# A change to a kernel

A Trainium2 kernel in raw Bass. Each change is traced through the code before it is run; then its result is given, and at the end why.

## The inputs

The reference program's inputs, by name, type and shape:

~~~text
x: float32 [3125, 256]
src: int32 [50000]
dst: int32 [50000]
edge_weight: float32 [50000]
L0_gnn_eps: float32 []
L0_gnn_W1: float32 [256, 512]
L0_gnn_b1: float32 [512]
L0_gnn_g1: float32 [512]
L0_gnn_beta1: float32 [512]
L0_gnn_W2: float32 [512, 1024]
L0_gnn_b2: float32 [1024]
L0_gnn_g2: float32 [1024]
L0_gnn_beta2: float32 [1024]
L0_gnn_W3: float32 [1024, 512]
L0_gnn_b3: float32 [512]
L0_gnn_g3: float32 [512]
L0_gnn_beta3: float32 [512]
L0_gnn_W4: float32 [512, 256]
L0_gnn_b4: float32 [256]
L0_ffn_router_w1: float32 [256, 128]
L0_ffn_router_b1: float32 [128]
L0_ffn_router_w2: float32 [128, 6]
L0_ffn_router_b2: float32 [6]
L0_ffn_expert_w1: float32 [6, 256, 256]
L0_ffn_expert_b1: float32 [6, 256]
L0_ffn_expert_w2: float32 [6, 256, 256]
L0_ffn_expert_b2: float32 [6, 256]
L0_ffn_expert_w3: float32 [6, 256, 256]
L0_ffn_expert_b3: float32 [6, 256]
L1_gnn_kernel: float32 [256, 256]
L1_gnn_bias: float32 [256]
L1_ffn_attention_mask: float32 [8, 1, 1, 128]
L1_ffn_wr: float32 [256, 1]
L1_ffn_br: float32 [1]
L1_ffn_w1: float32 [256, 1024]
L1_ffn_b1: float32 [1024]
L1_ffn_w2: float32 [1024, 256]
L1_ffn_b2: float32 [256]
L2_gnn_W1l: float32 [512, 256]
L2_gnn_b1: float32 [512]
L2_gnn_W1r: float32 [512, 256]
L2_gnn_W2l: float32 [256, 512]
L2_gnn_b2: float32 [256]
L2_gnn_W2r: float32 [256, 512]
L2_ffn_W_gat: float32 [256, 16]
L2_ffn_att_src: float32 [4, 4]
L2_ffn_att_dst: float32 [4, 4]
L2_ffn_b_gat: float32 [16]
L2_ffn_ln_gamma: float32 [16]
L2_ffn_ln_beta: float32 [16]
L2_ffn_W1: float32 [4, 256, 512]
L2_ffn_b1: float32 [4, 512]
L2_ffn_W2: float32 [4, 512, 256]
L2_ffn_b2: float32 [4, 256]
L2_ffn_edge_index: int32 [2, 32768]
L3_gnn_W: float32 [256, 256]
L3_gnn_b: float32 [256]
L3_ffn_gate_w: float32 [256, 16]
L3_ffn_gate_b: float32 [16]
L3_ffn_w1: float32 [16, 256, 512]
L3_ffn_b1: float32 [16, 512]
L3_ffn_w2: float32 [16, 512, 256]
L3_ffn_b2: float32 [16, 256]
L3_ffn_gamma: float32 [256]
L3_ffn_beta: float32 [256]
~~~

## The kernel

This version passes the check below. Parts that the changes do not touch are left out, as marked.

~~~python
from contextlib import ExitStack
import numpy as np
import concourse.bass as bass
import concourse.mybir as mybir
F32 = mybir.dt.float32
I32 = mybir.dt.int32
U32 = mybir.dt.uint32
U16 = mybir.dt.uint16
BF16 = mybir.dt.bfloat16
ALU = mybir.AluOpType
ACT = mybir.ActivationFunctionType
AX = mybir.AxisListType
N = 3125
P = 125
NT = N // P
D = 256
DK = D // 128
LANES = 128
# ... lines 19 to 34 left out
CHUNKS = [(c * CHUNK, min(CHUNK, N - c * CHUNK)) for c in range(FULL + 1)]
# ... lines 36 to 47 left out
SLOT = 5 * CHUNK
CELLS = N * NT
DUMP = P * CELLS
assert E_FULL == ET - 2 and 0 < E_TAIL < LANES
assert DUMP + ET * LANES <= LANES * CELLS < 2 ** 24
# ... lines 53 to 55 left out
Y_AT = 0
ACC_AT = Y_AT + NT * D
LATER_AT = ACC_AT + NT * D
WEIGHTS_AT = LATER_AT + 2304
YT_AT = WEIGHTS_AT + 4096
X_AT = YT_AT + DK * N
TMP_AT = X_AT + NT * D
ARENA = X_AT + 8 * N
REC_AT = ARENA - 2 * TG
EARLY_AT = REC_AT
ROW_AT = REC_AT - N
class Steps:
    def __init__(self, eng, sem):
        self.eng, self.sem, self.n, self.turn = eng, sem, 0, 0
# ... lines 70 to 112 left out
    def sem(self, name):
        self.sems.append(self.nc.alloc_semaphore(f"{self.name}_{name}"))
        return self.sems[-1]
# ... lines 116 to 119 left out
class Arena:
    def __init__(self, tensor, at, end=ARENA):
        self.t, self.at, self.end = tensor, at, end
    def take(self, *shape, rows=LANES, dtype=None):
        words = int(np.prod(shape))
        assert self.at + words <= self.end, (self.at, words, self.end)
        v = self.t[0:rows, self.at:self.at + words]
        self.at += words
        if dtype is not None:
            v = v.bitcast(dtype)
        if len(shape) == 2:
            v = v.rearrange("p (a b) -> p a b", a=shape[0])
        elif len(shape) == 3:
            v = v.rearrange("p (a b c) -> p a b c", a=shape[0], b=shape[1])
        return v
# ... lines 135 to 138 left out
def constants(nc, ctx, arena):
    def sb(name, shape):
        return ctx.enter_context(nc.sbuf_tensor(name, shape, F32))[:, :]
    a = Arena(arena, 0)
    c = {
        "ident": sb("ident", [LANES, LANES]),
        "ones": sb("ones", [LANES, LANES]),
        "before": sb("before", [LANES, LANES]),
        "after": sb("after", [LANES, LANES]),
        "zeros": arena[:, YT_AT:YT_AT + CLEARS],
        "lane": sb("lane", [LANES, LANES]),
        "reach": sb("nodes_reach", [P, NT]),
# ... lines 151 to 157 left out
    with Phase(nc, "const") as ph:
# ... lines 159 to 179 left out
        def _(dve):
            dve.wait_ge(s, 6)
            dve.tensor_copy(c["lane"], c["lane_i"])
            dve.tensor_copy(c["reach"], c["reach_i"]).then_inc(counted, 1)
# ... lines 184 to 186 left out
            dve.tensor_scalar_mul(c["reach"], c["reach"], float(SOURCES))
# ... lines 188 to 200 left out
        self.loaded, self.numbered, self.sent = sems("loaded"), sems("numbered"), sems("sent")
        self.step, self.totalled, self.summed = sems("step"), sems("totalled"), sems("summed")
        self.at = [0] * len(DIGITS)
# ... lines 204 to 217 left out
        for to, of in zip((self.rec[0].bitcast(I32), self.slot[0]), self.given):
# ... lines 219 to 261 left out
        for at in range(0, n, g):
# ... lines 263 to 298 left out
        self.at[k] = end
# ... lines 300 to 304 left out
class NumberingInSum:
    def __init__(self, order, k, first, prefix, each):
        self.order, self.k, self.first, self.at, self.each = order, k, first, prefix, each
# ... lines 308 to 315 left out
    def on_vector(self, dve, step):
# ... lines 317 to 329 left out
        if step == len(CELL_STEPS) - 1:
# ... lines 331 to 341 left out
        for _ in self.order.totals(dve, self.st, self.k):
# ... lines 343 to 345 left out
        for _ in range(self.pieces):
# ... lines 347 to 357 left out
class Reach:
    def __init__(self, nc, ctx, c, order, a, lanes_first, ends, w):
        self.c, self.order, self.lanes_first, self.ends, self.given = c, order, lanes_first, ends, w
        at = a.at
        self.compared = a.take(NT, LANES, rows=P)
        a.at = at
        self.found = a.take(NT, TG, rows=P)
        a.at = at
# ... lines 366 to 369 left out
        self.keep, self.apart = a.take(TG), a.take(TG)
# ... lines 371 to 382 left out
        self.loaded, self.copied, self.weights = (ph.sem(s) for s in ("edges_loaded", "firsts_copied", "attention_loaded"))
        self.lanes_loaded, self.asked = (ph.sem(s) for s in ("firsts_loaded", "lanes_found"))
        self.ready, self.step, self.guarded = ph.sem("ends_ready"), ph.sem("reach_step"), ph.sem("guard_set")
# ... lines 386 to 433 left out
    def lanes_of(self, dve, st):
        dve.wait_ge(self.lanes_loaded, 16)
        st.then(dve.tensor_tensor(self.compared, across(self.lanes, NT), over(self.c["reach"], LANES), ALU.is_lt))
# ... lines 437 to 440 left out
    def segments(self, dve, st):
# ... lines 442 to 445 left out
        st.done(tt(self.keep, key, self.key[:, 0:TG], ALU.is_equal))
# ... lines 447 to 450 left out
        st.then(dve.tensor_copy(self.carried, self.keep[:, 0:1]))
        st.then(dve.memset(self.keep[:, 0:1], 0.0))
        st.done(ts(self.apart, self.keep, -1.0, BIG, ALU.add, ALU.mult))
# ... lines 454 to 460 left out
    def ends_of(self, dve, st, part):
        dve.wait_ge(self.fetched, 16 * NT)
        for t in range(9 * part, min(9 * part + 9, NT)):
            st.done(dve.tensor_scalar(self.found[:, t, :], self.found[:, t, :], self.c["reach"][:, t:t + 1], None,
# ... lines 465 to 472 left out
class Edges:
    def __init__(self, keep, a, small):
        self.idx_w = keep.take(ET, dtype=I32)
        self.val_w = keep.take(ET)
# ... lines 477 to 483 left out
def clear_cells(act, table, sem, zeros, before=None):
    view = table.rearrange("(p f) o -> p (f o)", p=LANES)
    width = zeros.shape[1]
    for i, at in enumerate(range(0, CELLS, width)):
        n = min(width, CELLS - at)
# ... lines 489 to 491 left out
def edge_cells(nc, name, c, a, edges, src, dst, weight, clear, order):
# ... lines 493 to 496 left out
    with Phase(nc, name) as ph:
        step, loaded, blank, numbered = (ph.sem(s) for s in ("dve_step", "edges_loaded", "pads_blank", "dumps_numbered"))
# ... lines 499 to 516 left out
        def _(dve):
# ... lines 518 to 530 left out
            def cells(to, within, bucket):
# ... lines 532 to 535 left out
                st.then(stt(to, within, float(CELLS), key, ALU.mult, ALU.add))
# ... lines 537 to 550 left out
            cells(edges.idx_f, s_within, s_bucket)
            st.then(dve.tensor_copy(key, spare))
            cells(edges.idx_wf, d_within, d_bucket)
# ... lines 554 to 570 left out
        self.at, self.used, self.ready = 0, [0] * len(tables), None
# ... lines 572 to 576 left out
    def run(self, ph, pool, windows=None, between=None):
# ... lines 578 to 593 left out
        self.at = end
# ... lines 595 to 598 left out
def merge_equal(nc, name, c, a, edges, chain, windows, clear):
    eq = a.take(2, WIN * (WIN + 1) * LANES // 2).bitcast(BF16)
    eq_own = a.take(2, WIN * LANES // 2).bitcast(BF16).rearrange("p h (t f) -> p h t f", f=LANES)
    before = a.take(LANES // 2).bitcast(BF16)
# ... lines 603 to 606 left out
    with Phase(nc, name) as ph:
        turned, compared, own, summed, step, set_, taken = (
            ph.sem(s) for s in ("cells_turned", "compared", "own_ready", "equal_summed", "dve_step", "marks_set",
# ... lines 610 to 620 left out
        def _(pe):
# ... lines 622 to 632 left out
            for b, windows in enumerate(batches):
                if b >= 2:
                    pe.wait_ge(taken, b - 1)
                for w in windows:
                    pe.wait_ge(own, w + 1)
# ... lines 638 to 649 left out
        def _(dve):
# ... lines 651 to 654 left out
            dve.tensor_copy(before, c["before"]).then_inc(set_, 1)
            dve.wait_ge(set_, 3)
            def compare(w):
# ... lines 658 to 665 left out
                tt(eq_own[:, h, :, :], diagonal, across(before, WIN), ALU.mult).then_inc(own, 1)
# ... lines 667 to 686 left out
def degrees(nc, name, c, a, edges, degree, chain, clear, cleared, blank, guards):
# ... lines 688 to 690 left out
    with Phase(nc, name) as ph:
        step, ready, used, blanked = (ph.sem(x) for x in ("dve_step", "group_ready", "group_used", "tables_blanked"))
# ... lines 693 to 697 left out
        def _(act):
            each = (WINDOWS - first - 4) * CLEARS / CELLS
# ... lines 700 to 733 left out
                                         start=(first and h == 0 and j == 0), stop=(final and h == 1 and j == GROUP - 1))
                    last.then_inc(used, 1)
            turn(0, first=True)
            with pe.Fori(1, turns - 1) as i:
                turn(i)
            turn(turns - 1, final=True)
def cell_steps():
    for n, (_, cols) in enumerate(CHUNKS):
        each = SLOT // cols if cols == CHUNK else -(-NT // 2)
        for s in range(0, NT, each):
            yield n, s, min(each, NT - s), n * CHUNK * NT + s * cols, cols
CELL_STEPS = list(cell_steps())
# ... lines 746 to 755 stand in the diff
        cells = a.take(n_f, SLOT)
    else:
        cells = a.take(n_raw, SLOT)
    views = [t.rearrange("(p f) o -> p (f o)", p=LANES) for t in tables]
    eye = None if own is None else a.take(P, rows=P)
    with Phase(nc, name) as ph:
# ... lines 762 to 767 stand in the diff
            ps = ph.psum("sum", [LANES, 2, 4, 512])
        if aside is not None:
            aside.begin(ph, ps, features is not None)
# ... lines 771 to 776 stand in the diff
                sp.dma_start(bias[0], bias[1].unsqueeze(0).to_broadcast([P, D])).then_inc(loaded, 16)
            for k, (_, _, blocks, at, cols) in enumerate(CELL_STEPS):
                n = blocks * cols
                if k >= n_raw:
                    sp.wait_ge(converted if counts else used, k - n_raw + 1)
# ... lines 782 to 787 stand in the diff
                h = n % 2
                if counts:
                    pe.wait_ge(converted, k + 1)
                    now = cells[:, k % n_f, :]
                else:
                    pe.wait_ge(arrived[k % n_raw], 16 * (k // n_raw) + 16)
                    now = cells[:, k % n_raw, :]
                if first == 0 and n >= 2:
                    pe.wait_ge(copied, DK * (n - 1) if features is not None else tiles[n - 2][-1] + 1)
                if aside is not None:
                    aside.on_tensor(pe, k)
                for s in range(first, first + blocks):
                    at = (s - first) * cols
                    start, stop = s == 0, s == NT - 1
                    if features is not None:
# ... lines 803 to 810 left out
                if first == 0 and own is not None:
                    if n == 0:
                        pe.wait_ge(eye_ready, 1)
# ... lines 814 to 820 left out
        def _(act):
            if aside is not None:
                aside.on_scalar(act, nc)
            if features is None or scale is not None:
                return
            for n, (at, cols) in enumerate(CHUNKS):
                sums_done(act, n)
                for m in range(DK):
                    act.copy(features[:, m, at:at + cols], ps[:, n % 2, m, 0:cols]).then_inc(copied, 1)
        @block.vector
        def _(dve):
            st = Steps(dve, step)
            if own is not None:
                st.then(dve.tensor_scalar_add(own, own, 1.0))
                dve.tensor_scalar_mul(eye, c["ident"][0:P, 0:P], own[:, 0:1]).then_inc(eye_ready, 1)
            def sums(n):
                at, cols = CHUNKS[n]
                sums_done(dve, n)
                if scale is not None:
                    for m in range(DK):
                        dve.tensor_tensor(features[:, m, at:at + cols], ps[:, n % 2, m, 0:cols], scale[:, at:at + cols],
                                          ALU.mult).then_inc(copied, 1)
                elif into is not None:
                    for j, t in enumerate(tiles[n]):
                        of, x = ps[0:P, n % 2, j, 0:D], into[:, t, :]
                        if inverse is None:
                            dve.tensor_tensor(x, x, of, ALU.add).then_inc(copied, 1)
                        else:
                            dve.scalar_tensor_tensor(x, of, inverse[:, t:t + 1], x, ALU.mult, ALU.add).then_inc(copied, 1)
                    if stats is not None:
                        for t in tiles[n]:
                            dve.wait_ge(copied, t + 1)
                            st.done(dve.bn_stats(stats[:, t, :], into[:, t, :]))
            if bias is not None:
                dve.wait_ge(loaded, 16)
                st.then(dve.tensor_tensor(into, into, across(bias[0], NT), ALU.add))
            after = {CHUNK_END[n] + 2: n for n in range(len(CHUNKS))}
            for k, (n, _, blocks, _, cols) in enumerate(CELL_STEPS):
                if counts:
# ... lines 860 to 865 stand in the diff
                if k in after:
                    sums(after[k])
                if aside is not None:
                    aside.on_vector(dve, k)
            for n in range(len(CHUNKS)):
                if CHUNK_END[n] + 2 >= len(CELL_STEPS):
                    sums(n)
OUT_BANKS = 4
def quads():
    return [(t, min(4, NT - t)) for t in range(0, NT, 4)]
def flat(ap):
    return ap.rearrange("p a b -> p (a b)")
def to_features(nc, name, c, arena, y, yt, prepare, table=None, loads=(), roots=None, beside=None, later=(), arrived=(),
                combine=None, product=None, product_table=None):
    with Phase(nc, name) as ph:
        loaded = ph.sem("loaded")
        step = ph.sem("dve_step")
# ... lines 883 to 888 left out
        weights, multiplied, taken = (ph.sem(s) for s in ("weights_loaded", "multiplied", "products_taken"))
# ... lines 890 to 892 left out
        beside_work(ph, block, beside)
# ... lines 894 to 943 left out
        def _(pe):
            if yt is None:
# ... lines 946 to 956 left out
            def multiply(q, first, n):
                w = product[0]
                pe.wait_ge(copied, DK * q + DK)
                for t in range(first, first + n):
                    if t >= 4:
                        pe.wait_ge(taken, t - 3)
                    for k in range(DK):
                        last = pe.matmul(ps[0:P, 4 + t % 4, 0:w.shape[2]], yt[:, k, t * P:(t + 1) * P], w[:, k, :],
# ... lines 965 to 977 left out
        def _(act):
            def root(t, n):
                act.activation(roots[:, t:t + n], roots[:, t:t + n], ACT.Sqrt).then_inc(rooted, 1)
            def copy(q, t, n):
                for k in range(DK):
                    u = DK * q + k
                    act.wait_ge(transposed, u + 1)
                    act.copy(yt[:, k, t * P:(t + n) * P], ps[:, u % banks, 0:n * P]).then_inc(copied, 1)
# ... lines 986 to 988 left out
            for q, (t, n) in enumerate(quads()):
                if combine is not None:
                    act.wait_ge(asked, q + 1)
                    root(t, n)
                    if q and yt is not None:
                        copy(q - 1, *quads()[q - 1])
                elif yt is not None:
                    copy(q, t, n)
            if combine is not None and yt is not None:
# ... lines 998 to 1000 left out
def row_statistics(dve, st, x, stats, mean, root, spare, tiles=range(NT), before=None, known=False):
    for t in tiles:
        if before is not None:
            before(t)
        if not known:
            st.done(dve.bn_stats(stats[:, t, :], x[:, t, :]))
# ... lines 1007 to 1009 left out
    stats, mean, root, spare = stats[:, lo:hi, :], mean[:, lo:hi], root[:, lo:hi], spare[:, lo:hi]
    st.then(dve.tensor_tensor(mean, stats[:, :, 1], stats[:, :, 4], ALU.add))
    st.then(dve.tensor_scalar_mul(mean, mean, 0.5))
    st.then(dve.tensor_tensor(spare, stats[:, :, 1], mean, ALU.subtract))
    st.then(dve.tensor_tensor(spare, spare, spare, ALU.mult))
    st.then(dve.tensor_tensor(root, stats[:, :, 2], stats[:, :, 5], ALU.add))
    st.then(dve.scalar_tensor_tensor(root, root, 1.0 / (2 * half), spare, ALU.mult, ALU.add))
    return dve.tensor_scalar_add(root, root, EPS)
def layer_norm(nc, name, c, arena, x, y, yt, table=None, loads=(), beside=None, plus=None, later=(), arrived=(),
               combine=None, a=None, product=None, product_table=None, known=None):
    a = a or Arena(arena, TMP_AT)
    stats = a.take(NT, 6, rows=P) if known is None else known
    mean, root, spare = (a.take(NT, rows=P) for _ in range(3))
    def prepare(dve, st, quad_ready, asked, rooted, take=None):
        def add(t):
            xt, acc = x[:, t, :], plus[0][:, t, :]
            if plus[1] is None:
                st.then(dve.tensor_tensor(xt, xt, acc, ALU.add))
            else:
                st.then(dve.scalar_tensor_tensor(xt, acc, plus[1][:, t:t + 1], xt, ALU.mult, ALU.add))
# ... lines 1030 to 1034 left out
        if combine is None:
            row_statistics(dve, st, x, stats, mean, root, spare, before=plus and add, known=known is not None)\
# ... lines 1037 to 1051 left out
        for q, (first, n) in enumerate(quads()):
            row_statistics(dve, st, x, stats, mean, root, spare, range(first, first + n),
# ... lines 1054 to 1062 left out
    to_features(nc, name, c, arena, y, yt, prepare, table, loads, roots=root, beside=beside,
                later=later, arrived=arrived, combine=combine, product=product, product_table=product_table)
ELU_RING = 12
class NormElu:
    def __init__(self, a, ph, h, stats, gamma, beta):
        m = self.m = h.shape[1]
        self.h, self.stats, self.gamma, self.beta = h, stats, gamma, beta
        self.mv = a.take(m, 2)
        self.g, self.b, self.scale, self.shift = (a.take(m) for _ in range(4))
        self.e = a.take(ELU_RING, CHUNK)
        self.loaded, self.step, self.asked, self.rooted, self.scaled, self.exp_done, self.split, self.lowered, self.done = (
            ph.sem(s) for s in ("norm_loaded", "norm_step", "root_asked", "root_ready", "scale_ready", "exp_done",
                                "split_ready", "exp_lowered", "elu_done"))
# ... lines 1076 to 1079 left out
    def dve_scale(self, dve):
        st = Steps(dve, self.step)
        for f in range(self.m):
            st.done(dve.bn_aggr(self.mv[:, f, :], self.stats[:, f, :]))
        st.all()
        dve.tensor_scalar_add(self.scale, self.mv[:, :, 1], EPS).then_inc(self.asked, 1)
        dve.wait_ge(self.rooted, 1)
        st.then(dve.reciprocal(self.scale, self.scale))
        dve.wait_ge(self.loaded, 32)
        st.then(dve.tensor_tensor(self.scale, self.scale, self.g, ALU.mult))
        st.then(dve.tensor_tensor(self.shift, self.mv[:, :, 0], self.scale, ALU.mult))
        dve.tensor_tensor(self.shift, self.b, self.shift, ALU.subtract).then_inc(self.scaled, 1)
    def act_scale(self, act):
        act.wait_ge(self.asked, 1)
        act.activation(self.scale, self.scale, ACT.Sqrt).then_inc(self.rooted, 1)
        act.wait_ge(self.scaled, 1)
    def act_chunk(self, act, n):
        at, cols = CHUNKS[n]
        for f in range(self.m):
# ... lines 1099 to 1101 left out
            act.activation(self.e[:, u % ELU_RING, 0:cols], self.h[:, f, at:at + cols], ACT.Exp,
                           bias=self.shift[:, f:f + 1], scale=self.scale[:, f:f + 1]).then_inc(self.exp_done, 1)
        for f in range(self.m):
            act.wait_ge(self.exp_done, n * self.m + f + 1)
            act.activation(self.h[:, f, at:at + cols], self.h[:, f, at:at + cols], ACT.Relu,
                           bias=self.shift[:, f:f + 1], scale=self.scale[:, f:f + 1]).then_inc(self.split, 1)
    def dve_chunk(self, dve, n):
        at, cols = CHUNKS[n]
# ... lines 1110 to 1128 left out
def dense(nc, name, products, bias, out, func, stats=None, beside=None, norm=None):
    m = out.shape[1]
    with Phase(nc, name) as ph:
        loaded = ph.sem("weights_loaded")
# ... lines 1133 to 1137 left out
        beside_work(ph, block, beside)
# ... lines 1139 to 1173 left out
        def _(dve):
            if elu is not None:
                elu.dve_scale(dve)
            def measure(n):
                at, cols = CHUNKS[n]
                if stats is None:
                    return
                for fo in range(m):
                    dve.wait_ge(free, n * m + fo + 1)
                    dve.bn_stats(stats[:, fo, n * 6:n * 6 + 6], out[:, fo, at:at + cols])
            ahead(elu, lambda n: elu.dve_chunk(dve, n), measure)
def project(nc, name, ht, w, w_dram, out, bias=None, add=False, table=None, arrives={}, later=(), beside=None,
            norm=None):
    with Phase(nc, name) as ph:
        loaded = ph.sem("loaded")
        multiplied = ph.sem("multiplied")
        added = ph.sem("added")
        step = ph.sem("dve_step")
# ... lines 1192 to 1194 left out
        beside_work(ph, block, beside)
# ... lines 1196 to 1259 left out
def send_to_experts(nc, name, c, a, y, one, two, slots, expert_of, table, numbering=None):
# ... lines 1261 to 1271 left out
    before = a.take(LANES)
    with Phase(nc, name) as ph:
        step, counted, ready, set_ = (ph.sem(x) for x in ("dve_step", "counted", "slots_ready", "constants_set"))
# ... lines 1275 to 1338 left out
def run_experts(nc, name, c, a, table, expert_of, hidden, last, out_table, func, beside=None, numbering=None):
    e, _, f = hidden[0][0].shape
# ... lines 1341 to 1355 left out
    with Phase(nc, name) as ph:
# ... lines 1357 to 1371 left out
        beside_work(ph, block, beside)
# ... lines 1373 to 1537 left out
def last_norm(nc, name, a, combine, x, y, gamma, beta, out):
    stats = a.take(NT, 6, rows=P)
    mean, root, spare = (a.take(NT, rows=P) for _ in range(3))
    g, b = a.take(D, rows=P), a.take(D, rows=P)
    with Phase(nc, name) as ph:
        loaded, step, asked, rooted, ready, stored = (
            ph.sem(s) for s in ("loaded", "dve_step", "root_asked", "root_ready", "quad_ready", "stored"))
# ... lines 1545 to 1547 left out
        def _(dve):
# ... lines 1549 to 1561 left out
            for q, (first, n) in enumerate(quads()):
                row_statistics(dve, st, y, stats, mean, root, spare, range(first, first + n),
# ... lines 1564 to 1582 left out
def best_two(dve, st, c, scores, tmp, asked, answered):
    e = scores.shape[2]
    rank, one, two, rest, m1, m2, exp, total = tmp
# ... lines 1586 to 1604 left out
def router(nc, name, c, a, src_t, w_dram, b_dram, scores, softmax=False, picks=None, plus=None, beside=None):
# ... lines 1606 to 1610 left out
    with Phase(nc, name) as ph:
        loaded = ph.sem("loaded")
        multiplied = ph.sem("multiplied")
        step = ph.sem("dve_step")
# ... lines 1615 to 1621 left out
        beside_work(ph, block, beside)
# ... lines 1623 to 1660 left out
def gated_half(nc, name, c, a, weights, yt, x, y, z, w, chosen, func, beside=None, stats=None):
# ... lines 1662 to 1667 left out
    own, rank, gate = (a.take(NT, rows=P) for _ in range(3))
# ... lines 1669 to 1672 left out
    with Phase(nc, name) as ph:
        routed, loaded, loaded_last, b_loaded = (ph.sem(s) for s in ("router_loaded", "weights_loaded", "last_loaded",
                                                                     "last_bias_loaded"))
        scored, row_ready = ph.sem("rows_scored"), ph.sem("row_ready")
        multiplied, written, summed, kept = (ph.sem(s) for s in ("multiplied", "hidden_written", "outputs_summed",
                                                                 "outputs_kept"))
        step = ph.sem("dve_step")
# ... lines 1680 to 1682 left out
        beside_work(ph, block, beside)
# ... lines 1684 to 1700 left out
        def _(pe):
            pe.wait_ge(routed, 32)
            for n, (at, cols) in enumerate(CHUNKS):
                if n >= 4:
                    pe.wait_ge(row_ready, n - 3)
                for k in range(DK):
                    last = pe.matmul(ps_h[0:P, n % 4, 0:cols], wr[:, k:k + 1].to_broadcast([LANES, P]),
                                     yt[:, k, at:at + cols], start=(k == 0), stop=(k == DK - 1))
                last.then_inc(scored, 1)
            def outputs(n):
                at, cols = CHUNKS[n]
                pe.wait_ge(written, units * n + units)
                for t in range(4 * n, 4 * n + cols // P):
                    if t >= 4:
                        pe.wait_ge(kept, t - 3)
# ... lines 1716 to 1720 left out
            for n, (at, cols) in enumerate(CHUNKS):
                for m in range(units):
# ... lines 1723 to 1727 left out
                    for k in range(DK):
                        last = pe.matmul(ps_h[:, u % 4, 0:cols], w1[:, k, m * LANES:(m + 1) * LANES],
                                         yt[:, k, at:at + cols], start=(k == 0), stop=(k == DK - 1))
# ... lines 1731 to 1737 left out
        def _(act):
# ... lines 1739 to 1744 left out
            def keep(n):
                for t in range(4 * n, 4 * n + CHUNKS[n][1] // P):
                    act.wait_ge(summed, t + 1)
                    act.copy(z[:, t, :], ps_o[0:P, t % 4, 0:D]).then_inc(kept, 1)
            for n, (at, cols) in enumerate(CHUNKS):
# ... lines 1750 to 1755 left out
                if n:
                    keep(n - 1)
            keep(n)
        @block.vector
        def _(dve):
# ... lines 1761 to 1766 left out
            st.then(dve.tensor_reduce(own, spare.rearrange("p (t q) -> p t q", t=NT), AX.X, ALU.add))
            for t in range(NT):
                mine, lo, hi = own[:, t:t + 1], t * P, (t + 1) * P
# ... lines 1770 to 1774 left out
                st.then(dve.scalar_tensor_tensor(spare[:, lo:hi], row[:, lo:hi], mine, c["after"][0:P, 0:P],
                                                 ALU.is_equal, ALU.mult, accum_out=part[:, 2, t:t + 1]))
            st.then(dve.tensor_tensor(rank, part[:, 0, :], part[:, 1, :], ALU.add))
            st.then(dve.tensor_tensor(rank, rank, part[:, 2, :], ALU.add))
            st.then(dve.scalar_tensor_tensor(gate, rank, float(chosen), own, ALU.is_lt, ALU.mult))
            dve.wait_ge(b_loaded, 16)
            for t in range(NT):
                dve.wait_ge(kept, t + 1)
                st.then(dve.tensor_tensor(z[:, t, :], z[:, t, :], b2, ALU.add))
                st.then(dve.scalar_tensor_tensor(x[:, t, :], z[:, t, :], gate[:, t:t + 1], x[:, t, :], ALU.mult, ALU.add))
                st.done(dve.bn_stats(stats[:, t, :], x[:, t, :]))
# ... lines 1786 to 1788 left out
ROW = HEADS * GE + HEADS
# ... lines 1790 to 1792 left out
def attention_scores(nc, ctx, name, c, arena, reach, node, w, picks, src_table, starts_table, sums_table):
    a = Arena(arena, TMP_AT, REC_AT)
# ... lines 1795 to 1800 left out
    scale = a.take(2, LANES, rows=ROW)
    carry = a.take(2, ROW)
    share = a.take(2, ROW)
    edge, weight, a_dst = reach.edge, reach.weight, reach.a_dst
    head = lambda v: v.rearrange("p t (h g) -> p t h g", h=HEADS)
    by_head = lambda v: v.rearrange("p (h g) -> p h g", h=HEADS)
    def edge_sums():
        with Phase(nc, name + "_sums") as ph:
# ... lines 1809 to 1816 left out
            step = ph.sem("dve_step")
# ... lines 1818 to 1822 left out
            def _(sp):
                with nc.allow_non_contiguous_dma(reason="one word a node"):
                    sp.wait_ge(reach.ends_stored, 16)
                    sp.dma_start(reach.start, reach.ends[0:N, :].rearrange("(t p) o -> p (t o)", p=P))\
# ... lines 1827 to 1834 left out
            def _(pool):
# ... lines 1836 to 1838 left out
                gather(first_row, src_table, reach.first_key, started)
                for b, (at, n) in enumerate(BATCHES):
                    for t in range(at, at + n):
                        gather(edge[:, t, :], src_table, reach.source[:, t:t + 1], gathered[b])
                    if b == 0:
                        pool.wait_ge(starts_ready, 1)
                        for t in range(NT):
                            pool.indirect_dma_start(
                                starts_table, bass.IndirectOffsetOnAxis(ap=reach.start_i[:, t:t + 1].bitcast(U32), axis=0),
                                node[:, t, ROW:SRC_ROW], None).then_inc(spread, 16)
                pool.wait_ge(stored, 16 * len(BATCHES))
                gather(end_row, sums_table, reach.first_end, end_fetched)
                pool.wait_ge(merged, 1)
                pool.indirect_dma_start(sums_table, bass.IndirectOffsetOnAxis(ap=reach.first_end.bitcast(U32), axis=0),
                                        end_row, None).then_inc(sent, 16)
                pool.wait_ge(sent, 16)
                for t in range(NT):
                    gather(sums[:, t, :], sums_table, reach.end_i[:, t:t + 1], collected)
                pool.wait_ge(collected, 16 * NT)
            @block.scalar
            def _(act):
# ... lines 1860 to 1863 left out
                act.activation(scale, scale, ACT.Exp).then_inc(answered, 1)
# ... lines 1865 to 1867 left out
            def _(pe):
                pe.transpose(ps_w[0:ROW, 0:LANES], reach.whole.to_broadcast([LANES, ROW]), c["ident"]).then_inc(turned, 1)
# ... lines 1870 to 1878 left out
            def _(dve):
# ... lines 1880 to 1882 left out
                st.then(dve.tensor_scalar_add(reach.start, reach.start, 1.0))
                dve.tensor_copy(reach.start_i, reach.start).then_inc(starts_ready, 1)
# ... lines 1885 to 1893 left out
                for h in range(HEADS):
                    st.done(scan(a_dst[:, :, h], reach.keep, a_dst[:, :, h], 0.0, ALU.mult, ALU.add))
                st.all()
                for b, (at, n) in enumerate(BATCHES):
# ... lines 1898 to 1903 left out
                    for h in range(HEADS):
                        before = edge[:, at - 1, ROW + h:ROW + h + 1] if b else -BIG
                        st.done(scan(edge[:, r, ROW + h], reach.apart[:, r], weight[:, r, h], before, ALU.add, ALU.max))
# ... lines 1907 to 1914 left out
                    st.done(tt(back, back, over(reach.keep[:, r], HEADS), ALU.mult))
# ... lines 1916 to 1933 left out
                st.done(tt(scale[:, 0, :], then[:, 1, :], now[:, 1, :], ALU.subtract))
                st.then(tt(scale[:, 1, :], ps[0:ROW, LANES:2 * LANES], now[:, 1, :], ALU.subtract))
                st.then(ts(scale, scale, LOWEST, 0.0, ALU.max, ALU.min))
                dve.sem_inc(asked, 1)
                dve.wait_ge(answered, len(BATCHES) + 1)
                st.done(tt(scale[:, 0, :], scale[:, 0, :], whole, ALU.mult))
                st.then(tt(scale[:, 1, :], scale[:, 1, :], ps[0:ROW, 0:LANES], ALU.mult))
                st.then(scan(now[:, 0, :], scale[:, 0, :], scale[:, 1, :], 0.0, ALU.mult, ALU.add))
                dve.sem_inc(chained, 1)
                dve.wait_ge(returned, 1)
                st.done(ts(carry[:, 0, :], ps_b[:, 0:ROW], reach.carried[:, 0:1], 1.0, ALU.mult, ALU.mult))
                st.then(ts(carry[:, 1, :], ps_b[:, ROW:2 * ROW], reach.barred[:, 0:1], 1.0, ALU.add, ALU.mult))
# ... lines 1946 to 1959 left out
    def finish():
        k = HEADS * GE
        f = Arena(arena, a.at, REC_AT)
# ... lines 1963 to 1968 left out
        with Phase(nc, name + "_norm") as ph:
            loaded, step, asked, rooted, e_asked, e_done = (
                ph.sem(x) for x in ("loaded", "dve_step", "root_asked", "root_ready", "exp_asked", "exp_done"))
# ... lines 1972 to 2004 left out
                act.wait_ge(asked, 1)
                act.activation(root, root, ACT.Sqrt).then_inc(rooted, 1)
                act.wait_ge(e_asked, 1)
                act.activation(picks[6], picks[6], ACT.Exp).then_inc(e_done, 1)
    edge_sums()
    finish()
def residual_layers(nc, w, out):
    Phase.cleared = []
    dram = lambda name, shape, dt=F32: nc.dram_tensor(name, shape, dt, kind="Internal").ap()
    edge_tables = [dram(f"attention_edges_by_digit{k}", (EGP, 1)) for k in range(len(DIGITS))]
    lanes_first = dram("attention_lanes_first", (LANES, 1))
    ends = dram("attention_ends", (N + 1, 1))
# ... lines 2017 to 2022 stand in the diff
    pair_results = dram("results_by_expert", (PAIR_ROWS, D))
    with ExitStack() as ctx:
        arena = ctx.enter_context(nc.sbuf_tensor("arena", [LANES, ARENA], F32))[:, :]
        sb = lambda name, shape, dt=F32: ctx.enter_context(nc.sbuf_tensor(name, shape, dt))[:, :]
        c = constants(nc, ctx, arena)
        degree = sb("degree", [P, NT])
        def node(at, rows=P):
            return arena[0:rows, at:at + NT * D].rearrange("p (t d) -> p t d", d=D)
        x, y, acc = node(X_AT), node(Y_AT), node(ACC_AT)
        yt = arena[:, YT_AT:YT_AT + DK * N].rearrange("p (k n) -> p k n", k=DK)
        tmp = lambda: Arena(arena, TMP_AT, REC_AT)
        cleared = [ctx.enter_context(nc.semaphore(f"counts_cleared{k}")) for k in range(2)]
        cleared_w = ctx.enter_context(nc.semaphore("weights_cleared"))
        landed = [ctx.enter_context(nc.semaphore(f"counts_landed{k}")) for k in range(2)]
        landed_w = ctx.enter_context(nc.semaphore("weights_landed"))
        zeros = c["zeros"]
        zeros_u = zeros.bitcast(U16)
        clears = [(adjacent[k], cleared[k], zeros_u) for k in range(2)] + [(adjacent_w, cleared_w, zeros)]
        all_clear = [(sem, 16 * -(-CELLS // z.shape[1])) for _, sem, z in clears]
        early = Arena(arena, TMP_AT, EARLY_AT)
        later = Arena(arena, LATER_AT, WEIGHTS_AT)
        edges = Edges(later, Arena(arena, ACC_AT, LATER_AT), early)
        build_at = early.at
        e = w["L2_ffn_edge_index"]
        order = EdgeOrder(nc, ctx, c, [later, Arena(arena, REC_AT)], edge_tables, e[1, :], e[0, :])
        row_stats = sb("row_stats", [P, NT * 6]).rearrange("p (t s) -> p t s", t=NT)
        edge_cells(nc, "edges", c, early, edges, w["src"], w["dst"], w["edge_weight"], clears[0], order)
        chain = Chain(landed, adjacent, all_clear[0:2], edges.idx, edges.val, SOLO)
        chain_w = Chain([landed_w], [adjacent_w], all_clear[2:], edges.idx_w, edges.val_w)
        early.at = build_at
        merge_equal(nc, "equal", c, early, edges, chain, 34, clears[1])
        chain.ready = None
        x_view = w["x"].rearrange("(t p) d -> p t d", p=P)
        eps1 = sb("one_plus_eps", [P, 1])
        layer_norm(nc, "L0g_norm", c, arena, x, y, None,
                   loads=[(x, x_view), (eps1, w["L0_gnn_eps"].unsqueeze(0).to_broadcast([P, 1]))], beside=(chain, 5))
# ... lines 2059 to 2065 stand in the diff
        stats = [sb(f"batch_stats{i}", [LANES, 8 * 6 * len(CHUNKS)]).rearrange("p (m s) -> p m s", m=8) for i in range(2)]
        x_parts = [(t, end, ctx.enter_context(nc.semaphore(f"residual_loaded{t}")))
                   for t, end in ((0, 8), (8, 16), (16, NT))]
        h1, h2, h3 = wide(Y_AT, 4), wide(X_AT, 8), wide(Y_AT, 4)
        w1, w2, w3, w4 = (weight(WEIGHTS_AT, k, f) for k, f in ((2, 512), (4, 1024), (8, 512), (4, 256)))
        turns = {1: 5, 2: 20, 3: 21}
        row_bias = sb("row_bias", [P, D])
        before = None
        for i, (src, h, ws) in enumerate(((yt, h1, w1), (h1, h2, w2), (h2, h3, w3)), 1):
            m = h.shape[1]
            dense(nc, f"L0g_mlp{i}", [(src, ws, w[f"L0_gnn_W{i}"])], (small[:, 0:m], w[f"L0_gnn_b{i}"]), h,
                  ACT.Identity, stats[i % 2][:, 0:m, :], beside=(chain_w, turns[i]), norm=before)
            before = (Arena(arena, YT_AT, X_AT), h, stats[i % 2][:, 0:m, :], w[f"L0_gnn_g{i}"], w[f"L0_gnn_beta{i}"])
        project(nc, "L0g_out", h3, w4, w["L0_gnn_W4"], x, (row_bias, w["L0_gnn_b4"]), add=True,
                arrives={t: s for t, _, s in x_parts}, beside=(chain_w, 5), norm=before,
                later=[(s, x[:, t:end, :], x_view[:, t:end, :]) for t, end, s in x_parts])
        def sparse_experts(name, e, a, spare, one, two, w_one, w_two, target, hidden, last_layer, func,
                           beside=None, numbering=None):
# ... lines 2084 to 2087 left out
            run_experts(nc, name, c, a, pair_rows, expert_of, hidden, last_layer, pair_results, func, beside,
# ... lines 2089 to 2091 left out
        layer_norm(nc, "L0f_norm", c, arena, x, y, yt, beside=(chain_w, 2))
        a = tmp()
        picks = best_two_places(a, 6)
        _, one, two, _, _, _, w_two, w_one = picks
        at = a.at
# ... lines 2097 to 2099 left out
        dense(nc, "L0f_hidden", [(yt, wr, w["L0_ffn_router_w1"])], (small[:, 0:1], w["L0_ffn_router_b1"]), rh, ACT.Relu,
              beside=(chain_w, 2))
        spare = Arena(arena, WEIGHTS_AT, YT_AT)
        router(nc, "L0f_router", c, spare, rh, w["L0_ffn_router_w2"], w["L0_ffn_router_b2"], scores, softmax=True,
               picks=picks, beside=(chain_w, 2))
        a.at = at
        order.work(Arena(arena, ACC_AT, LATER_AT), Arena(arena, YT_AT, X_AT), 22)
        combine = sparse_experts(
            "L0f", 6, a, Arena(arena, WEIGHTS_AT, YT_AT), one, two, w_one, w_two, x,
            [(w["L0_ffn_expert_w1"], w["L0_ffn_expert_b1"]), (w["L0_ffn_expert_w2"], w["L0_ffn_expert_b2"])],
            (w["L0_ffn_expert_w3"], w["L0_ffn_expert_b3"]), ACT.Relu, (chain_w, None),
            NumberingInExperts(order, 0, 10, 3))
        wk = a.take(2, D)
        layer_norm(nc, "L1g_norm", c, arena, x, y, yt, combine=combine, a=a, product=(wk, w["L1_gnn_kernel"], None, acc))
        dense_sum(nc, "L1g_sum", c, tmp(), [adjacent_w], acc, into=x, bias=(row_bias, w["L1_gnn_bias"]),
                  beside=(order, 0, 212), stats=row_stats)
        layer_norm(nc, "L1f_norm", c, arena, x, y, yt, known=row_stats, beside=(order, 0, 8))
        gated_half(nc, "L1f", c, tmp(), Arena(arena, WEIGHTS_AT, YT_AT), yt, x, y, acc, w, max(1, int(0.5 * N)) - 1,
                   ACT.Gelu_apprx_tanh, beside=(order, 0, TG), stats=row_stats)
        layer_norm(nc, "L2g_norm", c, arena, x, y, yt, known=row_stats)
        inv = sb("inverse_degree", [P, NT])
        inv_row = arena[:, ROW_AT:ROW_AT + N]
# ... lines 2122 to 2128 stand in the diff
        a = Arena(arena, LATER_AT, YT_AT)
        w1l, w1r, w2l, w2r = a.take(2, 512), a.take(2, 512), a.take(4, D), a.take(4, D)
        dense(nc, "L2g_hidden", [(agg_t, w1l, w["L2_gnn_W1l"]), (yt, w1r, w["L2_gnn_W1r"])],
              (small[:, 0:4], w["L2_gnn_b1"]), ht, ACT.Relu, beside=(order, 1, 72))
        project(nc, "L2g_rows", ht, w2l, w["L2_gnn_W2l"], y, beside=(order, 1, 36))
        project(nc, "L2g_own", ht, w2r, w["L2_gnn_W2r"], x, (row_bias, w["L2_gnn_b2"]), add=True,
                beside=(order, 1, 36))
        gat = {n: w["L2_ffn_" + n] for n in ("W_gat", "att_src", "att_dst", "b_gat", "ln_gamma", "ln_beta")}
# ... lines 2137 to 2143 stand in the diff
        _, one, two, _, _, _, w_two, w_one = picks
        attention_scores(nc, ctx, "L2f_gat", c, arena, reach, node_rows, gat, picks, src_table, starts_table, sums_table)
        a = tmp()
        combine = sparse_experts("L2f", GE, a, Arena(arena, LATER_AT, YT_AT), one, two, w_one, w_two, x,
                                 [(w["L2_ffn_W1"], w["L2_ffn_b1"])], (w["L2_ffn_W2"], w["L2_ffn_b2"]), ACT.Gelu)
        wk = a.take(2, D)
# ... lines 2150 to 2156 stand in the diff
        _, one, two, _, _, _, w_two, w_one = picks
        at = a.at
        scores = a.take(NT, 16, rows=P)
        router(nc, "L3f_router", c, a, yt, w["L3_ffn_gate_w"], w["L3_ffn_gate_b"], scores, picks=picks)
        a.at = at
        combine = sparse_experts("L3f", 16, a, Arena(arena, LATER_AT, YT_AT), one, two, w_one, w_two, y,
                                 [(w["L3_ffn_w1"], w["L3_ffn_b1"])], (w["L3_ffn_w2"], w["L3_ffn_b2"]), ACT.Relu)
        last_norm(nc, "L3f_last", a, combine, x, y, w["L3_ffn_gamma"], w["L3_ffn_beta"], out)
def inverse(nc, name, degree, inv, first, c=None, inv_row=None):
    with Phase(nc, name) as ph:
        step, ready, turned = (ph.sem(s) for s in ("dve_step", "inverse_ready", "rows_turned"))
        ps = None if inv_row is None else ph.psum("row", [LANES, len(quads()), 512])
        block = ph.block()
        @block.vector
        def _(dve):
            st = Steps(dve, step)
            st.then(first(dve))
            dve.reciprocal(inv, inv).then_inc(ready, 1)
        if inv_row is None:
            return
        @block.tensor
        def _(pe):
            pe.wait_ge(ready, 1)
            for q, (t, n) in enumerate(quads()):
                for j in range(n):
                    last = pe.transpose(ps[:, q, j * P:(j + 1) * P], inv[:, t + j:t + j + 1].to_broadcast([P, LANES]),
# ... lines 2183 to 2185 left out
        def _(act):
            for q, (t, n) in enumerate(quads()):
                act.wait_ge(turned, q + 1)
                act.copy(inv_row[:, t * P:(t + n) * P], ps[:, q, 0:n * P])
# ... lines 2190 to 2209 left out
~~~

## The check

Each version is built for the chip and then run in the instruction-level simulator with its race detector on. The run must end, and the outputs must be finite and agree with the reference within bounds. A version can fail by a data race, a semaphore race, a deadlock, NaN or inf, wrong values, a read of memory that it has not written, or a refusal by the build. The simulator fills memory that was never written with NaN and refuses most reads of bytes that still belong to an earlier tile. The race detector takes semaphore waits and drains, with what follows from them, as order. Queue order serves between TensorE's matmuls and transposes, except in the row-tile case below; on another engine it does not order a compute instruction's write after an earlier compute instruction's read, whatever the distance. It also counts as data races, when nothing orders them, two engines on one PSUM bank and 32-partition quadrant, reads included; two matmuls from different row tiles of one tiling mode into one bank and quadrant; and two Pool instructions in which different Q7 cores both read or both write the same 16 partitions, the cores being counted from each operand's start partition. A wait on an engine's compute instruction covers its earlier compute instructions. Most reads of SBUF or PSUM bytes last written under another tensor's name are refused, padding included.

## Change 1, to the kernel above

~~~diff
--- before.py
+++ after.py
@@ -746,10 +746,11 @@
 FOLD_STEP, LANES_STEP, ENDS_STEP = 2, 20, 27
 CHUNK_END = [max(k for k, s in enumerate(CELL_STEPS) if s[0] == n) for n in range(len(CHUNKS))]
 def dense_sum(nc, name, c, a, tables, rows, features=None, scale=None, into=None, inverse=None, bias=None, own=None,
-              beside=None, aside=None, stats=None):
+              beside=None, aside=None, stats=None, keep=None):
     counts = len(tables) == 2
     n_raw = 3 if counts else 5
-    n_f = 2
+    n_f = 2 if keep is None else 3
+    kept_view = None if keep is None else keep.rearrange("(p f) o -> p (f o)", p=LANES)
     if counts:
         raw = a.take(n_raw, 2, SLOT // 2).rearrange("p r h w -> p (r h w)").bitcast(U16)
         raw = raw.rearrange("p (r h w) -> p r h w", r=n_raw, h=2)
@@ -762,6 +763,7 @@
         arrived = [ph.sem(f"cells_loaded{h}") for h in range(n_raw)]
         converted, used, copied = (ph.sem(s) for s in ("cells_converted", "cells_used", "sums_copied"))
         step, loaded, eye_ready = (ph.sem(s) for s in ("dve_step", "weights_loaded", "eye_ready"))
+        kept = [ph.sem(f"cells_kept{h}") for h in range(n_f)] if keep is not None else None
         if features is not None:
             ps = ph.psum("sum", [LANES, 2, DK, 512])
         else:
@@ -771,6 +773,10 @@
         block = ph.block()
         beside_work(ph, block, beside)
         tiles = [range(at // P, (at + cols) // P) for at, cols in CHUNKS]
+        def keep_cells(sp, k):
+            _, _, blocks, at, cols = CELL_STEPS[k]
+            n = blocks * cols
+            sp.dma_start(kept_view[:, at:at + n], cells[:, k % n_f, 0:n]).then_inc(kept[k % n_f], 16)
         @block.sync
         def _(sp):
             if bias is not None:
@@ -782,6 +788,14 @@
                 for h, view in enumerate(views):
                     to = raw[:, k % n_raw, h, 0:n] if counts else cells[:, k % n_raw, 0:n]
                     sp.dma_start(to, view[:, at:at + n]).then_inc(arrived[k % n_raw], 16)
+                if keep is not None and k >= n_raw:
+                    keep_cells(sp, k - n_raw)
+            if keep is not None:
+                for k in range(len(CELL_STEPS) - n_raw, len(CELL_STEPS)):
+                    sp.wait_ge(converted, k + 1)
+                    keep_cells(sp, k)
+                for h in range(n_f):
+                    sp.wait_ge(kept[h], 16 * len(range(h, len(CELL_STEPS), n_f)))
         @block.tensor
         def _(pe):
             for k, (n, first, blocks, _, cols) in enumerate(CELL_STEPS):
@@ -860,6 +874,8 @@
                     dve.wait_ge(arrived[k % n_raw], 32 * (k // n_raw) + 32)
                     if k >= n_f:
                         dve.wait_ge(used, k - n_f + 1)
+                        if keep is not None:
+                            dve.wait_ge(kept[k % n_f], 16 * (k // n_f))
                     w = blocks * cols
                     dve.tensor_tensor(cells[:, k % n_f, 0:w], raw[:, k % n_raw, 0, 0:w], raw[:, k % n_raw, 1, 0:w],
                                       ALU.add).then_inc(converted, 1)
@@ -2017,6 +2033,7 @@
     starts_table = dram("attention_starts", (EGP, HEADS))
     sums_table = dram("attention_sums", (EGP, SRC_ROW))
     adjacent = [dram(f"edge_counts{k}", (LANES * CELLS, 1), U16) for k in range(2)]
+    adjacent_f = dram("edge_counts", (LANES * CELLS, 1))
     adjacent_w = dram("edge_weights", (LANES * CELLS, 1))
     src_table = dram("gat_src_rows", (N, SRC_ROW))
     pair_rows = dram("rows_by_expert", (PAIR_ROWS, D))
@@ -2059,7 +2076,7 @@
         lanes = lambda v: v.rearrange("(p r) d -> p (r d)", p=LANES)
         degrees(nc, "degrees", c, Arena(arena, TMP_AT, EARLY_AT), edges, degree, chain, clears[2], all_clear[2],
                 [lanes(pair_rows), lanes(starts_table)], [ends])
-        dense_sum(nc, "L0g_sum", c, tmp(), adjacent, y, features=yt, own=eps1, beside=(chain_w, 26))
+        dense_sum(nc, "L0g_sum", c, tmp(), adjacent, y, features=yt, own=eps1, keep=adjacent_f, beside=(chain_w, 26))
         wide = lambda at, m: arena[:, at:at + m * N].rearrange("p (m n) -> p m n", m=m)
         weight = lambda at, k, f: arena[:, at:at + k * f].rearrange("p (k f) -> p k f", k=k)
         small = sb("column_bias", [LANES, 8])
@@ -2122,7 +2139,7 @@
         inverse(nc, "L2g_inverse", degree, inv, lambda dve: dve.tensor_scalar_max(inv, degree, 1.0), c, inv_row)
         agg_t = arena[:, ACC_AT:ACC_AT + DK * N].rearrange("p (k n) -> p k n", k=DK)
         order.work(Arena(arena, LATER_AT + 1536, YT_AT), Arena(arena, TMP_AT + 5 * SLOT, ROW_AT), 16)
-        dense_sum(nc, "L2g_sum1", c, Arena(arena, TMP_AT, ROW_AT), adjacent, y, features=agg_t, scale=inv_row,
+        dense_sum(nc, "L2g_sum1", c, Arena(arena, TMP_AT, ROW_AT), [adjacent_f], y, features=agg_t, scale=inv_row,
                   beside=(order, 1, 24), aside=NumberingInSum(order, 1, 0, 7, 3))
         a = tmp()
         ht = a.take(4, N)
@@ -2137,7 +2154,7 @@
         a = Arena(arena, ACC_AT, YT_AT)
         node_rows = a.take(NT, SRC_ROW, rows=P)
         reach = Reach(nc, ctx, c, order, a, lanes_first, ends, gat)
-        dense_sum(nc, "L2g_sum2", c, tmp(), adjacent, y, into=x, inverse=inv, beside=(reach,), aside=reach, stats=row_stats)
+        dense_sum(nc, "L2g_sum2", c, tmp(), [adjacent_f], y, into=x, inverse=inv, beside=(reach,), aside=reach, stats=row_stats)
         layer_norm(nc, "L2f_norm", c, arena, x, y, yt, known=row_stats, product=(reach.w, None, None, node_rows), product_table=src_table)
         picks_at = sb("gat_picks", [P, GE + 3 * NT * GE + 4 * NT])
         picks = best_two_places(Arena(picks_at, 0, picks_at.shape[1]), GE)
@@ -2150,7 +2167,7 @@
         layer_norm(nc, "L3g_norm", c, arena, x, y, yt, combine=combine, a=a,
                    product=(wk, w["L3_gnn_W"], (row_bias, w["L3_gnn_b"]), acc))
         inverse(nc, "L3g_inverse", degree, inv, lambda dve: dve.tensor_scalar_add(inv, degree, 1.0))
-        dense_sum(nc, "L3g_sum", c, tmp(), adjacent, acc, into=x, inverse=inv, stats=row_stats)
+        dense_sum(nc, "L3g_sum", c, tmp(), [adjacent_f], acc, into=x, inverse=inv, stats=row_stats)
         layer_norm(nc, "L3f_norm", c, arena, x, y, yt, known=row_stats)
         a = tmp()
         picks = best_two_places(a, 16)
~~~

### Trace

1. The hunks in order.
- Signature: `keep=None` is added. `n_f` becomes 3 with `keep`, and `kept_view` is a [128, CELLS] view of the new table.
- Semaphores: three `cells_kept{h}` exist when `keep` is given.
- `keep_cells`: a store on sync from `cells[:, k % n_f, 0:n]` to `kept_view`, incrementing `kept[k % n_f]` by 16.
- Sync loop: a store of step k-3 follows the load of step k, then a tail of three stores and three final waits.
- Vector: a wait on `kept[k % n_f]` precedes the conversion.
- DRAM: `adjacent_f`, fp32, LANES*CELLS words.
- Callers: L0g_sum passes `keep=adjacent_f`. L2g_sum1, L2g_sum2 and L3g_sum pass `[adjacent_f]` in place of two uint16 tables.

2. Trip counts. `P` is 125, `NT` 25 and D 256. Four PSUM tiles per half and `range(4 * n, 4 * n + cols // P)` give CHUNK = 500, so SLOT = 2500. Chunks 0 to 5 have 500 columns and five steps of five blocks each. Chunk 6 has 125 columns and `-(-NT // 2)` = 13, so steps of 13 and 12 blocks. There are 32 steps, k = 0 to 31. The passing L1g_sum streams the same list.

3. Does the saved table cover every word? Full chunks write 6 * 12500 = 75000 words per lane. Chunk 6 starts at 75000 and writes 1625 then 1500, ending at 78125 = CELLS. All 128 lanes are stored. The raw slots are loaded over the same range of both tables, so the sum written by `dve.tensor_tensor(... ALU.add)` is defined over each stored width. Every later read is of written words, under the name `edge_counts`.

4. Is the store ordered after the conversion? At k = 3 sync executes `sp.wait_ge(converted ..., k - n_raw + 1)`, which is converted >= 1, loads step 3 and stores step 0. At k = 17 it waits for 15 and stores step 14 from slot 2. At k = 31 it waits for 29 and stores step 28 from slot 1. The tail waits for 30, 31 and 32 and stores steps 29, 30 and 31. In-loop steps are 0 to 28, so all 32 occur once. Slot k % 3 still holds step k: step k+3 cannot be converted until that store lands, as step 5 checks.

5. Can Vector overwrite a slot being stored or multiplied? At k = 3 it waits used >= 1 and kept[0] >= 16. At k = 17: used >= 15 and kept[2] >= 80, meaning stores 2, 5, 8, 11 and 14, which number five. At k = 31: used >= 29 and kept[1] >= 160, for stores 1, 4 through 28, which number ten. Each count equals all stores issued to that slot by then. Both readers are covered.

6. Can partial increments of two stores satisfy one wait? The Trainium skill's DMA page warns that two DMAs in flight on one semaphore can fill each other's count. Store k+3 needs converted >= k+4, and conversion k+3 waited for the full count of store k. One store per semaphore is in flight, so the warning does not apply.

7. Does a cycle appear? Vector at k = 3 needs load 3 and store 0. Sync issues both after converted >= 1, which Vector gave at k = 0. Tensor's `used` for step 0 needs only conversion 0. At k = 6 Vector needs store 3, issued after converted >= 4, already given. The tail needs only conversions up to 32, none of which needs a tail store: conversion 31 needs store 28, issued in the loop. No cycle in this chain.

8. Do the final waits match? Slots 0, 1 and 2 receive 11, 11 and 10 stores; `len(range(h, 32, 3))` gives the same. Sync therefore outlasts every store before the phase ends, and `adjacent_f` is landed before L2g_sum1, many phases later.

9. Space in L0g_sum. Raw takes 3 * 2 * 1250 = 7500 words and converted cells 3 * 2500 = 7500; the eye takes 125, total 15125. `tmp()` runs from X_AT + 6400 to X_AT + 25000 - 2*TG, so 18600 - 2*TG words. It fits unless TG exceeds 1737. `idx_w`, `val_w` and part of the order share `later`, 2304 words, so ET is at most 1152; TG's definition is left out. No refusal is shown.

10. Does the extra 2500-word growth cover live data? The chain beside this phase is `chain_w`, whose `idx_w` and `val_w` come from `keep.take`, here `later`, outside TMP. Persistent order records lie in `later` and from REC_AT on, outside this arena. The first chain's tables must already be complete for this sum to read them. No printed buffer is hit.

11. Space in the consumers. One table gives `n_raw` = 5 and `a.take(5, SLOT)` = 12500 words. The former form took 7500 + 5000 = 12500. In L2g_sum1 the second arena given to `order.work` starts at `TMP_AT + 5 * SLOT`, exactly where the cells end. L2g_sum2 and L3g_sum keep the same footprint.

12. Streaming in the consumers. Sync reuses a slot at `used >= k - 4`; Tensor waits `arrived[k % 5] >= 16 * (k // 5) + 16`. At k = 5 that is 32 on slot 0, and load 5 was issued after used >= 1, which itself followed Tensor's wait for load 0. At k = 31, slot 1, it is 112 after seven loads. Neither slot nor semaphore is shared early. L1g_sum already runs this path with `into`.

13. Values: the saved fp32 cell is the very sum the other mode recomputed, so `rows`, `scale` and `inverse` meet identical operands. No printed write changes the edge-count tables between L0 and L2.

14. Does losing `converted` expose the `aside` work? Formerly Tensor's step k followed Vector's conversion k, hence Vector's aside work of step k-1. Vector also waited `used >= k - 1`. In the fp32 path both vanish, so L2g_sum1 and L2g_sum2 first combine `aside` with this path. PSUM reuse for sums stays guarded: `pe.wait_ge(copied, ...)` applies from chunk 2, and `sums(n)` calls `sums_done`. Chunk 1 has no `copied` wait, so an aside's use of the second half before step 5 would need its own semaphore. `begin`, `on_tensor` and the bodies of `on_vector` are left out. The printed parts name explicit semaphores (`totalled`, `summed`, `lanes_loaded`, `fetched`), and `lanes_of` and `ends_of` wait explicitly. Nothing printed shows a dependence on the lost order.

15. Deadlock through `aside`: in this loop the change only removes Vector's waits on loads and `used`, and Tensor's on `converted`. Removing waits adds no cycle.

16. Weighing. The store ring, its counts and its final drain close numerically, and the arenas match. The riskiest new access is the sync store from a converted slot; `dve.wait_ge(kept[k % n_f], 16 * (k // n_f))` closes it. The residual risk is a data race in the unprinted aside work under the looser pacing. The forecast is a pass.

Verdict before the run: it passes the check (chance of passing: 72 in 100).

### Result

The version passed the check.

## Why change 1 passed

A near version failed with a semaphore race:

~~~text
SemaphoreRace: DVE (I-6326) waits for semaphore $161 L0g_sum_cells_kept >= 16, which can be met by SP (I-5729) (incremented it to 16) and also by SP (I-5737) (incremented it to 48): on hardware the wait may pass after either.
~~~

From that version to this one:

~~~diff
--- before.py
+++ after.py
@@ -763,5 +763,6 @@
         arrived = [ph.sem(f"cells_loaded{h}") for h in range(n_raw)]
         converted, used, copied = (ph.sem(s) for s in ("cells_converted", "cells_used", "sums_copied"))
-        step, loaded, eye_ready, kept = (ph.sem(s) for s in ("dve_step", "weights_loaded", "eye_ready", "cells_kept"))
+        step, loaded, eye_ready = (ph.sem(s) for s in ("dve_step", "weights_loaded", "eye_ready"))
+        kept = [ph.sem(f"cells_kept{h}") for h in range(n_f)] if keep is not None else None
         if features is not None:
             ps = ph.psum("sum", [LANES, 2, DK, 512])
@@ -776,5 +777,5 @@
             _, _, blocks, at, cols = CELL_STEPS[k]
             n = blocks * cols
-            sp.dma_start(kept_view[:, at:at + n], cells[:, k % n_f, 0:n]).then_inc(kept, 16)
+            sp.dma_start(kept_view[:, at:at + n], cells[:, k % n_f, 0:n]).then_inc(kept[k % n_f], 16)
         @block.sync
         def _(sp):
@@ -794,5 +795,6 @@
                     sp.wait_ge(converted, k + 1)
                     keep_cells(sp, k)
-                sp.wait_ge(kept, 16 * len(CELL_STEPS))
+                for h in range(n_f):
+                    sp.wait_ge(kept[h], 16 * len(range(h, len(CELL_STEPS), n_f)))
         @block.tensor
         def _(pe):
@@ -874,5 +876,5 @@
                         dve.wait_ge(used, k - n_f + 1)
                         if keep is not None:
-                            dve.wait_ge(kept, 16 * (k - n_f + 1))
+                            dve.wait_ge(kept[k % n_f], 16 * (k // n_f))
                     w = blocks * cols
                     dve.tensor_tensor(cells[:, k % n_f, 0:w], raw[:, k % n_raw, 0, 0:w], raw[:, k % n_raw, 1, 0:w],
~~~

The delicate place is the reuse of a converted slot while its store to `kept_view` may be in flight. `dve.wait_ge(kept[k % n_f], 16 * (k // n_f))` keeps it right: each of the three slots has its own semaphore. At k = 3 Vector waits for 16 on `kept[0]`, which only store 0 can supply, since store 3 needs converted >= 4 and conversion 3 stands behind this wait. The same holds at k = 31: 160 on `kept[1]`, all ten stores from 1 to 28.

The near version had one semaphore and `dve.wait_ge(kept, 16 * (k - n_f + 1))`, again 16 at k = 3. Stores 0, 1 and 2 need only converted >= 1, 2 and 3, all given before that wait, so up to three stores could be in flight. The message names the wait for 16 and two SP stores, raising the count to 16 and to 48, likely stores 0 and 2. The rule is in the message and in the Trainium skill's DMA page: DMAs in flight that share a semaphore can fill each other's count, so where a wait counts only some of them, one is needed per in-flight slot.

The final waits, 16 times 11, 11 and 10, drain all 32 stores before the phase ends.

On a chip. No chip run of this version is shown, and a pass in the simulator leaves that open.

The trace in hindsight. The forecast was right. Step 6 decided it, with the counts of steps 4 and 5: one store per semaphore is in flight, which is exactly what the near version lacked.

Step 15 is false in "the change only removes Vector's waits on loads and `used`, and Tensor's on `converted`". Tensor also gains `pe.wait_ge(arrived[k % n_raw], 16 * (k // n_raw) + 16)`, and sync's reuse wait changes from converted >= k - 2 to used >= k - 4, so new dependences exist and the absence of a cycle did not follow from removal alone.

Steps 9, 10, 14 and 15 rested partly on left-out lines or a guess: the value of `TG`, what else lives in the arena, and the `aside` bodies. The pass settles those doubts for the checker.

To carry over. When stores from a ring of slots are added and a compute engine waits on them before reusing a slot, check how many stores can be in flight on each semaphore at that wait. With more than one, a count below their total does not name which store landed; one semaphore per slot, with the next store of that slot held behind the wait, does.
